# A change to a kernel

A Trainium2 kernel in Tile. Each change is traced through the code before it is run; then its result is given, and at the end why.

## The inputs

From the reference program:

~~~python
kernel_name = 'mk_decoder_postln_d1_seqx_r2_418d53'
~~~

The reference program's inputs, by name, type and shape:

~~~text
x: float32 [4, 1024, 512]
ctx_1024: float32 [4, 64, 512]
L0_attn_norm1_w: float32 [512]
L0_attn_norm2_w: float32 [512]
L0_attn_in_proj_w: float32 [2048, 512]
L0_attn_conv_w: float32 [1024, 1, 4]
L0_attn_conv_b: float32 [1024]
L0_attn_x_proj_w: float32 [64, 1024]
L0_attn_dt_proj_w: float32 [1024, 32]
L0_attn_dt_proj_b: float32 [1024]
L0_attn_A_log: float32 [1024, 16]
L0_attn_D: float32 [1024]
L0_attn_out_proj_w: float32 [512, 1024]
L0_attn_w1: float32 [2048, 512]
L0_attn_w2: float32 [2048, 512]
L0_attn_w3: float32 [512, 2048]
L0_xattn_Wq: float32 [512, 512]
L0_xattn_bq: float32 [512]
L0_xattn_Wk: float32 [512, 512]
L0_xattn_bk: float32 [512]
L0_xattn_Wv: float32 [512, 512]
L0_xattn_bv: float32 [512]
L0_xattn_Wo: float32 [512, 512]
L0_xattn_bo: float32 [512]
L0_xattn_w1: float32 [64, 3]
L0_xattn_b1: float32 [64]
L0_xattn_w2: float32 [64, 64]
L0_xattn_b2: float32 [64]
L0_xattn_w3: float32 [1, 64]
L0_xattn_b3: float32 [1]
L0_ffn_W: float32 [512, 512]
L0_ffn_b: float32 [512]
L0_ffn_R: float32 [8, 512]
L0_ffn_A: float32 [8, 16, 512]
L0_ffn_B: float32 [8, 512, 16]
~~~

## The kernel

This version passes the check below. Parts that the changes do not touch are left out, as marked.

~~~python
import math
from contextlib import ExitStack
import numpy as np
import concourse.bass as bass
import concourse.tile as tile
from concourse import mybir
from concourse.masks import make_identity
F32 = mybir.dt.float32
F32R = mybir.dt.float32r
I32 = mybir.dt.int32
AF = mybir.ActivationFunctionType
ALU = mybir.AluOpType
AX = mybir.AxisListType
PSUM = bass.MemoryType.PSUM
DRAM = bass.MemoryType.DRAM
P = 128
B, L, D = 4, 1024, 512
N = B * L
KD = D // P
DI, KI = 1024, 8
NS = 16
DTR = 32
T = 512
NT = T // P
NC = N // T
FF, KF = 2048, 16
# ... lines 27 to 53 left out
CP = {
# ... lines 55 to 82 left out
    "A": {
# ... lines 84 to 89 left out
        "project_add": [11.9255, 12.6361], "moments": [12.2801, 12.8953], "norm_r": 13.9379,
        "norm_x": [15.3091, 15.6071], "turn": [15.9897, 16.0545], "turn_hi": [16.6463, 16.7919],
# ... lines 92 to 95 left out
        "lora_add": [25.8719, 26.843], "moments2": [27.7427, 28.6662], "norm_r2": 29.8869,
        "norm_x2": [31.4522, 32.0695],
    },
    "V": -1.8160467800000006,
}
EARLY = ('load', 'keys', 'turn', 'turn_hi', 'turn_lo', 'query', 'query_add', 'query_hi', 'query_lo')
LATE = ('score', 'less_max', 'exps', 'sum', 'square', 'sum2')
DE = (1, 1, 1, 2, 3)
# ... lines 104 to 113 stand in the diff
    "f": (2, 2),
# ... lines 115 to 125 stand in the diff
V_N1, V_N2, V_CW, V_CB, V_DTB, V_D, V_BQ, V_BK = 0, 4, 8, 40, 48, 56, 64, 68
V_ALL = 72
def f32(t):
    return t.bitcast(F32)
def split(nc, hi, lo, x, eng=None):
    nc.scalar.copy(hi, x)
    (eng or nc.vector).tensor_tensor(lo, x, f32(hi), ALU.subtract)
def mm3(nc, ps, s, m, start, stop, **kw):
    nc.tensor.matmul(ps, s[0], m[0], start=start, stop=False, **kw)
    nc.tensor.matmul(ps, s[0], m[1], start=False, stop=False, **kw)
    nc.tensor.matmul(ps, s[1], m[0], start=False, stop=stop, **kw)
# ... lines 137 to 146 left out
def rsqrt_v(nc, pool, out, v, tag):
# ... lines 148 to 150 left out
    nc.vector.tensor_scalar(w.bitcast(I32), v.bitcast(I32), 1, None, ALU.logical_shift_right)
    nc.vector.tensor_scalar(
        r.bitcast(I32), w.bitcast(I32), -1.0, float(0x5F3759DF), ALU.mult, ALU.add
    )
    nc.vector.tensor_scalar(v, v, -0.5, None, ALU.mult)
    for i in range(3):
        nc.vector.tensor_tensor(w, r, r, ALU.mult)
        nc.vector.tensor_tensor(w, w, v, ALU.mult)
        nc.vector.scalar_tensor_tensor(out if i == 2 else r, w, 1.5, r, ALU.add, ALU.mult)
def rsqrt_p(nc, pool, out, v, tag):
# ... lines 161 to 169 stand in the diff
        nc.gpsimd.tensor_tensor(w, w, v, ALU.mult)
        nc.gpsimd.tensor_scalar(w, w, -0.5, 1.5, ALU.mult, ALU.add)
        nc.gpsimd.tensor_tensor(out if i == 2 else r, r, w, ALU.mult)
def moment(nc, pool, mv, x, tag):
    six = pool.tile([P, 6], F32, tag=tag + "six", name="six")
    nc.vector.bn_stats(six, x)
    nc.vector.bn_aggr(mv, six)
# ... lines 177 to 190 left out
def layer_norm(nc, pool, x, tag, rsqrt=rsqrt):
# ... lines 192 to 197 left out
    for t in range(n):
        nc.vector.tensor_scalar(
            x[:, t], x[:, t], mv[:, t, 0:1], r[:, t : t + 1], ALU.subtract, ALU.mult
# ... lines 201 to 203 left out
def steps(units):
    for u in units:
        u()
        yield
def weave(*streams):
    streams = list(streams)
    while streams:
        for s in list(streams):
            if next(s, streams) is streams:
                streams.remove(s)
def open_pool(tc, name, bufs, **kw):
    return tc.tile_pool(name=name, bufs=bufs, reuse_waits="tile", **kw)
# ... lines 216 to 220 left out
class InOrder:
    def __init__(self, tc, engine, last=None):
        self.tc, self.engine, self.last = tc, engine, {} if last is None else last
    def __getattr__(self, name):
# ... lines 225 to 229 left out
        def issue(*args, **kw):
            ins = f(*args, **kw)
            before = self.last.get(ins.ins.engine)
            if before is not None:
# ... lines 234 to 243 left out
class Slots:
    def __init__(self):
        self.now, self.due = 0, {}
    def at(self, d, phase, f, *args):
        self.due.setdefault((self.now + d, phase), []).append(lambda: f(*args))
    def run(self, phase):
        for f in self.due.pop((self.now, phase), ()):
            f()
def in_proj(nc, pp, w, at, xn):
    ps = pp.tile([P, T], F32, tag="mm", name="ps_in")
    for k in range(KD):
        s = slice(at, at + P)
        mm3(
# ... lines 257 to 260 left out
def put(nc, dr, c, jp, q, src):
    nc.sync.dma_start(dr["pk"][c][jp][:, :, q], src)
def mamba_in(tc, cn, a, dr, sx):
    pin = InOrder(tc, tc.nc)
    nc = pin
    ident, pvec = cn["ident"], cn["pvec"]
    slots = Slots()
    at, run = slots.at, slots.run
    with ExitStack() as ctx:
        up = sx.enter_context(open_pool(tc, "a_u", bufs=8, side="right"))
        pd = sx.enter_context(open_pool(tc, "a_pd", bufs=2, space=PSUM, side="right"))
        wp = ctx.enter_context(open_pool(tc, "a_w", bufs=1))
        xp = ctx.enter_context(open_pool(tc, "a_x", bufs=1))
        tp = ctx.enter_context(open_pool(tc, "a_t", bufs=2))
        sm = ctx.enter_context(open_pool(tc, "a_sm", bufs=2))
        pw = ctx.enter_context(open_pool(tc, "a_pw", bufs=2))
        qp = ctx.enter_context(open_pool(tc, "a_q", bufs=1, space=PSUM))
        pp = ctx.enter_context(open_pool(tc, "a_p", bufs=5, space=PSUM))
        wu = [wp.tile([P, KD, DI], F32R, tag=f"wu{i}", name=f"wu{i}") for i in range(2)]
        wz = [wp.tile([P, KD, DI], F32R, tag=f"wz{i}", name=f"wz{i}") for i in range(2)]
        wxp = [wp.tile([P, KI, P], F32R, tag=f"wxp{i}", name=f"wxp{i}") for i in range(2)]
        halo = wp.tile([P, KI, 3], F32, tag="halo", name="halo")
        wdt = up.tile([3 * DTR, DI], F32R, tag="wdt", name="wdt", bufs=1)
        def vec(at, n=1):
            return pvec[:, at : at + n]
        def load_in(w, base, half, engs):
            for k in range(KD):
                at = slice(base + half * 512, base + half * 512 + 512)
                s = slice(half * 512, half * 512 + 512)
# ... lines 290 to 293 left out
        def load_small(pool):
            nc = tc.nc
            for j in range(KI):
                w = pool.tile([P, DTR + 2 * NS], F32, tag="wx", name="wx", bufs=2)
# ... lines 298 to 301 left out
                    w[:, 0:DTR].unsqueeze(1).to_broadcast([P, 3, DTR]), 0.5, None, ALU.mult,
                )
                nc.vector.tensor_scalar(f[:, 96:112], w[:, 32:48], 0.25, None, ALU.mult)
                nc.vector.tensor_scalar(f[:, 112:128], w[:, 48:64], 0.5, None, ALU.mult)
                split(nc, wxp[0][:, j], wxp[1][:, j], f)
            w = pool.tile([3 * DTR, DI], F32, tag="wd", name="wd")
            for i in range(3):
# ... lines 309 to 316 stand in the diff
                for i, w in enumerate(("w1", "w2")):
                    later.append((a[w][:, k, at_f], dr["w12"][f][:, i, :, k]))
        class Weight:
            def __init__(self, src, dst):
                n = src.shape[-1]
                w = pw.tile([P, 512], F32, tag="pw", name="pw", bufs=2)[:, 0:n]
                nc.sync.dma_start(w, src)
                at(*AP["wh"], self.hi, w, n)
                at(*AP["wl"], self.lo, w, dst)
            def hi(self, w, n):
                self.pt = pw.tile([P, 2, 512], F32R, tag="pt", name="pt", bufs=1)[:, :, 0:n]
                nc.scalar.copy(self.pt[:, 0], w)
            def lo(self, w, dst):
                nc.gpsimd.tensor_tensor(self.pt[:, 1], w, f32(self.pt[:, 0]), ALU.subtract)
                nc.sync.dma_start(dst, f32(self.pt))
        class Step:
            def __init__(self, c):
                self.c, self.u, self.us, self.qr, self.xn = c, {}, {}, {}, ([], [])
                self.x = xp.tile([P, NT, D], F32, tag="x", name="x")
                nc.sync.dma_start(self.x, tokens(a["x"], c))
            def moments(self, t):
                if t == 0:
                    self.mv = sm.tile([P, NT, 2], F32, tag="nmv", name="mv")
# ... lines 340 to 346 left out
            def turn(self, k):
                ps = pp.tile([P, T], F32, tag="mm", name="ps_t")
                for t in range(NT):
                    nc.tensor.transpose(
                        ps[:, t * P : (t + 1) * P], self.x[:, t, k * P : (k + 1) * P], ident
# ... lines 352 to 354 left out
            def turn_hi(self, k, ps):
                for i in range(2):
                    self.xn[i].append(xp.tile([P, T], F32R, tag=f"xn{i}", name=f"xn{i}", bufs=6))
                nc.scalar.activation(self.xn[0][k], ps, AF.Copy, scale=vec(V_N1 + k))
            def turn_lo(self, k, ps):
                nc.vector.scalar_tensor_tensor(
                    self.xn[1][k], ps, vec(V_N1 + k), f32(self.xn[0][k]), ALU.mult, ALU.subtract
                )
            def conv(self, j):
                ps = in_proj(nc, pp, wu, j * P, self.xn)
# ... lines 365 to 372 left out
            def conv_start(self, j, ps, cv):
                cv.append(tp.tile([P, T], F32, tag="cv", name="cv", bufs=2))
# ... lines 375 to 381 left out
            def u_hi(self, j):
                self.us[j] = tp.tile([P, 2, T], F32R, tag="us", name="us", bufs=2)
                nc.scalar.copy(self.us[j][:, 0], self.u[j // 2][:, j % 2])
            def u_lo(self, j):
                us = self.us[j]
                nc.gpsimd.tensor_tensor(
                    us[:, 1], self.u[j // 2][:, j % 2], f32(us[:, 0]), ALU.subtract
                )
            def conv_taps(self, j, ps, cv):
# ... lines 391 to 397 left out
                if self.c % 2 == 0:
                    nc.scalar.copy(halo[:, j], ps[:, T - 3 :])
# ... lines 400 to 405 left out
            def conv_end(self, j, cv):
                u = self.u[j // 2][:, j % 2]
                nc.vector.scalar_tensor_tensor(u, u, 1.0, cv[0], ALU.add, ALU.mult)
                if j % 2:
                    put(nc, dr, self.c, j // 2, 2, self.u[j // 2])
            def x_proj(self, j):
# ... lines 412 to 414 left out
                mm3(
                    nc, self.xp, (wxp[0][:, j], wxp[1][:, j]), (us[:, 0], us[:, 1]),
                    j == 0, j == KI - 1,
                )
                if j == KI - 1:
                    at(1, 0, self.project)
                    at(1, 0, self.project_rest)
                    for b in range(KI):
                        at(*AP["b"][b], self.dt, b)
            def gate(self, j):
                ps = in_proj(nc, pp, wz, j * P, self.xn)
# ... lines 426 to 428 left out
            def gate_tanh(self, j, z, ps):
                z.append(tp.tile([P, T], F32, tag="z", name="z", bufs=2))
                nc.scalar.activation(z[0], ps, AF.Tanh, scale=0.5)
            def gate_end(self, j, z, ps):
                nc.vector.scalar_tensor_tensor(z[0], z[0], 1.0, ps, ALU.add, ALU.mult)
                nc.sync.dma_start(dr["pk"][self.c][j // 2][:, j % 2, 3], z[0])
            def project(self):
                self.pr = sp.tile([3 * DTR, T], F32R, tag="pr", name="pr", bufs=1)
                nc.scalar.copy(self.pr, self.xp[0:96])
                self.bc = sp.tile([P, T], F32, tag="bc", name="bc", bufs=1)
                nc.scalar.copy(self.bc, self.xp)
                nc.sync.dma_start(dr["b"][self.c], self.bc[96:112])
                at(2, 0, self.turn_c)
            def turn_c(self):
                ps = pp.tile([P, NT, P], F32, tag="mm", name="ps_c")
                for t in range(NT):
                    nc.tensor.transpose(ps[:, t], self.bc[:, t * P : (t + 1) * P], ident)
                at(0, 1, self.put_c, ps)
            def put_c(self, ps):
                ct = self.bc[:, 0 : NT * NS].rearrange("p (t n) -> p t n", n=NS)
                nc.scalar.copy(ct, ps[:, :, 112:128])
                nc.sync.dma_start(dr["c"][self.c], ct)
            def project_rest(self):
                nc.vector.tensor_tensor(
                    self.pr[32:64], self.xp[32:64], f32(self.pr[32:64]), ALU.subtract
                )
            def dt(self, j):
                g, i = divmod(j, 2 * 2)
# ... lines 457 to 467 left out
                if i == 2 * 2 - 1:
                    at(*AP["d4"], self.dt_log, g)
                    for jp in range(2):
                        at(*AP["d5"][jp], self.dt_sum, 2 * g + jp)
                        at(*AP["d6"][jp], self.dt_u, 2 * g + jp)
            def dt_add(self, e, r):
                nc.gpsimd.tensor_tensor(r, r, e[0], ALU.add)
            def dt_exp(self, j, ps, e, r):
                e.append(sp.tile([P, T], F32, tag="e", name="e", bufs=3))
# ... lines 477 to 480 left out
            def dt_round(self, e, q):
                (e,) = e
                nc.vector.tensor_scalar(q, e, 1.0, -1.0, ALU.add, ALU.add)
                nc.vector.tensor_tensor(e, e, q, ALU.subtract)
# ... lines 485 to 487 left out
            def pair(self, jp):
                return (t[:, jp % 2 * 2 : jp % 2 * 2 + 2] for t in self.qr[jp // 2])
            def dt_sum(self, jp):
                q, r = self.pair(jp)
                nc.vector.tensor_tensor(r, r, q, ALU.add)
                put(nc, dr, self.c, jp, 0, r)
            def dt_u(self, jp):
                q, r = self.pair(jp)
                nc.gpsimd.tensor_tensor(q, r, self.u.pop(jp), ALU.mult)
                put(nc, dr, self.c, jp, 1, q)
        def slot(c, j):
            run(0)
            if c < NC:
                now[0].conv(j)
            run(1)
            if c < NC:
                now[0].gate(j)
            run(2)
            if c < NC:
                if j == 0 and c + 1 < NC:
                    n = now[1] = Step(c + 1)
                    for t in range(NT):
# ... lines 510 to 514 left out
                if later and (c, j) >= WS:
                    Weight(*later.pop(0))
                if j == KI - 1:
                    now.pop(0)
                    now.append(None)
            run(3)
            slots.now += 1
        nc = tc.nc
        now = [Step(0), None]
        for t in range(NT):
            now[0].moments(t)
        now[0].scale()
        for t in range(NT):
            now[0].normed(t)
        for k in range(KD):
            now[0].turn(k)
            for d in range(2):
                for i in range(4):
                    run(i)
                slots.now += 1
        load_in(wu, 0, 0, [nc.vector])
        load_in(wu, 0, 1, [nc.vector, nc.gpsimd])
        with open_pool(tc, "a_ws", bufs=1) as ws:
            load_small(ws)
        sp = sx.enter_context(open_pool(tc, "a_sp", bufs=2, side="right"))
        nc = pin
        for c in range(NC):
            for j in range(KI):
# ... lines 543 to 545 left out
        assert not later
# ... lines 547 to 550 left out
    def rest():
        n = 12
        while slots.due:
            slot(NC, n)
            n += 1
            yield
    return rest()
def scan_mlp(tc, cn, a, dr, before, bx, then):
    pin = InOrder(tc, tc.nc)
    nc = pin
    ident = cn["ident"]
# ... lines 562 to 568 stand in the diff
        yp = sx.enter_context(open_pool(tc, "b_y", bufs=2))
# ... lines 570 to 576 stand in the diff
                self.g, self.n = divmod(k, NS)
                self.c, self.half = divmod(self.g, 2)
                self.first = self.c % (L // T) == 0
                self.da = {}
            def load(self, jp, q):
                pk = pks[self.g, jp, q] = kp.tile([P, 2, T], F32, tag=f"pk{q}", name=f"pk{q}")
                nc.sync.dma_start(pk, dr["pk"][self.c][2 * self.half + jp][:, :, q])
            def load_c(self):
                if self.half == 0:
                    cts[self.c] = bp.tile([P, NT, NS], F32, tag="c", name="c", bufs=2)
                    nc.sync.dma_start(cts[self.c], dr["c"][self.c])
            def load_b(self):
                bs[self.k] = bp.tile([P, 1, T], F32, tag="b", name="b")
                nc.sync.dma_start(
                    bs[self.k], dr["b"][self.c][self.n : self.n + 1].partition_broadcast(P)
                )
            def times_b(self, jp):
                if jp == 0:
                    self.hs = dp.tile([P, GJ, T], F32, tag="hs", name="hs")
                nc.gpsimd.tensor_tensor(
                    self.hs[:, 2 * jp : 2 * jp + 2], pks[self.g, jp, 1],
                    bs[self.k].to_broadcast([P, 2, T]), ALU.mult,
                )
            def exp(self, i):
                j = GJ * self.half + i
                self.da[i] = pd.tile([P, T], F32, tag="da", name="da")
                nc.scalar.activation(
                    self.da[i], pks[self.g, i // 2, 0][:, i % 2], AF.Exp,
                    scale=cn["aneg"][:, j, self.n : self.n + 1],
                )
            def scan(self, i):
                j, h = GJ * self.half + i, self.hs[:, i]
# ... lines 609 to 612 left out
            def carry(self):
                if self.first:
                    j = GJ * self.half
                    nc.scalar.copy(carry[:, j : j + GJ, self.n], self.hs[:, :, T - 1])
            def turn(self, t):
                self.ps = ph.tile([P, GJ, P], F32, tag="h", name="ps_h")
                for i in range(GJ):
                    nc.tensor.transpose(self.ps[:, i], self.hs[:, i, t * P : (t + 1) * P], ident)
            def times_c(self, t):
                c = cts[self.c][:, t, self.n : self.n + 1]
                ps = self.ps.rearrange("p i d -> p (i d)")
# ... lines 624 to 634 stand in the diff
            def load_uz(self, i, eng):
                jp, jj = divmod(GJ * self.half + i, 2)
                uz = uzs[self.g, i] = yp.tile([P, 2, T], F32, tag="uz", name="uz")
                eng.dma_start(uz, dr["pk"][self.c][jp][:, jj, 2:4])
            def end(self):
                for i in range(GJ):
# ... lines 641 to 655 stand in the diff
                nc.vector.scalar_tensor_tensor(
                    y[1], uzs[self.g, i][:, 0], cn["dhalf"][:, GJ * self.half + i :][:, 0:1], y[0],
                    ALU.mult, ALU.add,
# ... lines 659 to 673 stand in the diff
            for f in due.pop((now[0], phase), ()):
                f()
        class Mlp:
            def __init__(self, c):
                self.c = c
                self.h = xp.tile([P, NT, D], F32, tag="h", name="h", bufs=2)
                nc.sync.dma_start(self.h, tokens(a["x"], c))
                self.ws, self.ps, self.gs = {}, {}, {}
            def out_proj(self):
                self.ss = sm.tile([P, NT], F32, tag="ss", name="ss")
# ... lines 684 to 725 stand in the diff
            def norm_x(self, t):
                nc.scalar.activation(
                    self.hn[t], self.hn[t], AF.Copy, scale=self.r[:, t : t + 1]
                )
            def norm_add(self, t):
                nc.gpsimd.tensor_tensor(self.h[:, t], self.h[:, t], self.hn[t], ALU.add)
            def turns(self):
                yield from until(self.ready)
                for k in range(KD):
                    self.turn(k)
                    yield 1
            def turn(self, k):
# ... lines 738 to 741 left out
                ps = pp.tile([P, T], F32, tag="mm", name="ps_t")
                for t in range(NT):
                    nc.tensor.transpose(
                        ps[:, t * P : (t + 1) * P],
                        self.hn[t][:, k * P : (k + 1) * P], ident,
                    )
                at(*NP["u"], self.turn_hi, k, ps)
                at(*NP["l"], self.turn_lo, k, ps)
# ... lines 750 to 752 left out
            def turn_lo(self, k, ps):
                w = cn["pvec"][:, V_N2 + k : V_N2 + k + 1]
                nc.vector.scalar_tensor_tensor(
                    self.xn[1][:, k], ps, w, f32(self.xn[0][:, k]), ALU.mult, ALU.subtract
                )
            def product(self, f, i):
                if i == 0:
                    w3 = wp.tile([P, 2, D], F32R, tag="w3", name="w3", bufs=6)
                    nc.sync.dma_start(f32(w3), dr["w3"][f])
                    self.ws[f] = w3
# ... lines 763 to 766 left out
                w = wp.tile([P, 2, KD, P], F32R, tag="w12", name="w12")
                nc.sync.dma_start(
                    f32(w), dr["w12"][f // 4][:, i, :, :, f % 4 * P : (f % 4 + 1) * P]
                )
                self.ps[f, i] = pp.tile([P, T], F32, tag="mm", name="ps_ab")
                for k in range(KD):
                    mm3(
# ... lines 774 to 776 left out
                    if k < KD - 1:
                        yield 1
                for s in range(2) if i == 0 else range(2, 5):
                    at(*NP["g"][s], self.gate, f, s)
                yield 1
            def gate(self, f, i):
# ... lines 783 to 785 left out
                elif i == 1:
# ... lines 787 to 789 left out
                elif i == 2:
                    nc.vector.tensor_tensor(g, g, self.ps[f, 1], ALU.mult)
                elif i == 3:
                    nc.scalar.copy(s[:, 0], g)
                else:
                    nc.gpsimd.tensor_tensor(s[:, 1], g, f32(s[:, 0]), ALU.subtract)
            def out(self, q):
                fs = range(q * FG, (q + 1) * FG)
                if q == KF // FG - 1:
                    self.end()
                for t in range(NT):
                    s = slice(t * P, (t + 1) * P)
                    ps = pp.tile([P, D], F32, tag="mm", name="ps_m")
                    for f in fs:
                        g, w3 = self.gs[f][1], self.ws[f]
                        mm3(
                            nc, ps, (g[:, 0, s], g[:, 1, s]), (w3[:, 0], w3[:, 1]),
                            f == fs[0], f == fs[-1],
                        )
                        if f == fs[-1]:
                            at(*NP["f"], self.sum_x, t, ps)
                            if q == KF // FG - 1:
                                at(*NP["m"], self.end_moment, t)
                                if t == NT - 1:
                                    at(*NP["q"], self.end_r)
# ... lines 815 to 829 stand in the diff
                    yield from other.turns()
                else:
                    yield from until(now[0] + 4)
                yield from self.out(KF // FG - 1)
                return other
            def sum_x(self, t, ps):
                nc.vector.scalar_tensor_tensor(
                    self.h[:, t], ps, 0.5, self.h[:, t], ALU.mult, ALU.add
                )
            def end(self):
                self.mv = sm.tile([P, NT, 2], F32, tag="nmv", name="mv")
                self.r = sm.tile([P, NT], F32, tag="nrs", name="ln_r")
                self.nb = sm.tile([P, NT], F32, tag="nb", name="nb")
            def end_moment(self, t):
                moment(nc, sm, self.mv[:, t], self.h[:, t], "n")
            def end_r(self):
                eng, rsqrt = (nc.vector, rsqrt_v) if self.c == NC - 1 else (nc.gpsimd, rsqrt_p)
                v = sm.tile([P, NT], F32, tag="nv", name="ln_v")
# ... lines 848 to 851 left out
            def end_x(self, t):
# ... lines 853 to 862 left out
                if t == NT - 1:
                    nc.sync.dma_start(tokens(dr["x1"][self.c], 0), self.h)
        n = NC * 2 * NS
        all_steps = [Step(k) for k in range(n)]
        due, now = {}, [0]
        def step(k):
            return all_steps[k] if 0 <= k < n else None
# ... lines 870 to 877 stand in the diff
                    after.load(jp, i)
                if (k % NS, q) == (8, 0):
                    after.load_c()
            if q == 1 and this and this.n == 12:
                this.load_uz(0, nc.sync)
                this.load_uz(1, nc.sync)
            if before:
# ... lines 885 to 887 left out
            run(1)
            other()
            run(2)
# ... lines 891 to 893 left out
            if ahead:
                ahead.exp((q + 2) % GJ)
            if before:
                before.times_c(q)
                if q == GJ - 1 and before.n == NS - 1:
                    before.end()
            if nxt and q < 2:
                nxt.times_b(q)
            run(3)
            now[0] += 1
        for jp in range(2):
# ... lines 905 to 911 stand in the diff
        for i in range(2):
            step(0).exp(i)
        for k in range(2 * NS):
            for q in range(GJ):
                quarter(k, q, lambda: q % 2 or next(before, None))
        assert next(before, 0) == 0
        bx.close()
        wp = ctx.enter_context(open_pool(tc, "b_w", bufs=5, side="right"))
        xp = ctx.enter_context(open_pool(tc, "b_x", bufs=1, side="right"))
        gp = ctx.enter_context(open_pool(tc, "b_g", bufs=2, side="right"))
        sm = ctx.enter_context(open_pool(tc, "b_sm", bufs=2, side="right"))
        pp = ctx.enter_context(open_pool(tc, "b_p", bufs=3, space=PSUM, side="right"))
        def until(slot):
            while now[0] < slot:
                yield 0
# ... lines 927 to 929 left out
                had[0] += rate
                while had[0] >= 1:
                    had[0] -= 1
                    if not next(gen, 0):
                        had[0] = 0.0
            return go
        def first(mlp):
# ... lines 937 to 943 stand in the diff
                mlp = yield from mlp.run((lambda: Mlp(c + 1)) if c < NC - 2 else None)
        def last():
            mlp = Mlp(NC - 1)
            yield from first(mlp)
            yield from mlp.run()
        gen = stream()
        m = paced(gen, 1.9)
        for k in range(2 * NS, n + 2):
            for q in range(GJ):
                quarter(k, q, m)
        def alone(gen, rate=2):
            more = True
            while more is not None or due:
                run(0)
                run(1)
# ... lines 959 to 962 left out
                run(2)
                run(3)
                now[0] += 1
                if now[0] % 2:
                    yield
        for _ in alone(gen):
            pass
        sx.close()
        weave(alone(last()), then(pin, pp))
class Attention:
    TA = 256
    def __init__(self, tc, cn, a, dr, out):
        self.tc, self.nc, self.cn, self.a, self.dr, self.out = tc, tc.nc, cn, a, dr, out
        self.events, self.done, self.pn, self.pa, self.count = [], {}, None, None, 0
    def pool(self, ctx, name, bufs, **kw):
        return ctx.enter_context(open_pool(self.tc, name, bufs, **kw))
    def constants(self, cp):
# ... lines 980 to 1003 left out
        for r in (0, 32):
            nc.vector.tensor_copy(
                self.back[r : r + 16].rearrange("p a (b c) -> p (a b) c", c=DK),
                self.cn["ident"][r : r + 16, r : r + 16].unsqueeze(2).to_broadcast([16, H, DK]),
            )
        nc.gpsimd.memset(f32(self.kbd), 0.0)
    def start(self, ctx, pin, mm):
        self.pin, self.mm = pin, mm
        nc, a, dr, pvec = self.nc, self.a, self.dr, self.cn["pvec"]
        cp = self.pool(ctx, "c_c", 1)
        self.wq = wq = [cp.tile([P, KD, D], F32R, tag=f"wq{i}", name=f"wq{i}") for i in range(2)]
# ... lines 1015 to 1019 left out
        for _ in range(7):
            yield
        with ExitStack() as kx:
            kv = self.pool(kx, "c_kv", 1)
            ctx2 = kv.tile([P, KD, B, 2, SK], F32, tag="ctx2", name="ctx2")
            wk = kv.tile([P, KD, D], F32, tag="wk", name="wk")
            wv = kv.tile([P, KD, D], F32, tag="wv", name="wv")
            bv = kv.tile([P, D], F32, tag="bv", name="bv")
# ... lines 1028 to 1039 left out
            yield
            for hb in range(4):
                ps = mm.tile([P, T], F32, tag="mm", name="ps_k")[:, 0 : B * SK]
# ... lines 1043 to 1052 left out
                for i in range(2):
                    nc.sync.dma_start(dr["k"][:, :, i, hb], f32(ks[:, i]))
                nc.vector.tensor_reduce(self.ksum[:, hb], kf, AX.X, ALU.add)
                if hb % 2:
                    yield
            for b in range(B):
                ps = mm.tile([P, T], F32, tag="mm", name="ps_v")
# ... lines 1060 to 1064 left out
                vf = kv.tile([P, D], F32, tag="vf", name="vf", bufs=2)
                nc.vector.tensor_tensor(vf, ps, bv, ALU.add)
                vs = kv.tile([P, 2, D], F32R, tag="vs", name="vs", bufs=2)
                split(nc, vs[:, 0], vs[:, 1], vf)
                nc.sync.dma_start(dr["v"][b], f32(vs))
                yield
            for k in range(KD):
                load_split(nc, kv, wq[0][:, k], wq[1][:, k], a["wq"][:, k], nc.gpsimd)
            yield
        wp = self.pool(ctx, "c_vp", 1)
        self.vpd = wp.tile([P, 2, H // 2, P], F32R, tag="vp", name="vp")
# ... lines 1076 to 1087 left out
        for n in range(11 * 4 + 8):
            self.emit(n)
            yield
        self.emit()
    def rest(self, ctx):
        nc, a = self.tc.nc, self.a
        self.sp.append(self.pool(ctx, "c_sp1", 1, space=PSUM))
# ... lines 1095 to 1097 left out
        wp = self.pool(ctx, "c_w", 1)
        self.wo = [wp.tile([P, KD, D], F32R, tag=f"wo{i}", name=f"wo{i}") for i in range(2)]
        self.fb = wp.tile([P, D], F32, tag="fb", name="fb")
        self.bo = wp.tile([P, D], F32, tag="bo", name="bo")
        self.w1 = [
            wp.tile([P, KD, ER + E + 256], F32R, tag=f"w1{i}", name=f"w1{i}") for i in range(2)
        ]
        self.w2 = [wp.tile([P, KD, 256], F32R, tag=f"w2{i}", name=f"w2{i}") for i in range(2)]
        self.wb = [wp.tile([P, D], F32R, tag=f"wb{i}", name=f"wb{i}") for i in range(2)]
# ... lines 1107 to 1126 left out
    def at(self, pos, f, *args):
        self.count += 1
        self.events.append((pos, self.count, f, args))
    def emit(self, upto=None):
        now = sorted(e for e in self.events if upto is None or e[0] < upto)
# ... lines 1132 to 1137 left out
    def register(self, o, table, at, names=None):
# ... lines 1139 to 1154 left out
    def run(self):
        for i in range(4, 16):
            S = Scores(self, i) if i > 4 else self.early[4]
            at = 10.0 * (i - 4) - 18.96831769
            self.register(S, CP["S"], at, LATE if i == 4 else None)
            if i % 4 == 3:
                self.register(S, CP["E"], at)
        for i in range(16):
            self.register(Attend(self, i), CP["A"], 10.0 * i)
            if i % 4 == 0 and i:
                self.at(10.0 * i + CP["V"], self.values, i // 4)
        self.emit()
class Scores:
    def __init__(self, att, i):
        self.att, self.i, self.b = att, i, i // 4
        self.pc, self.e, self.ps, self.pq, self.qf = {}, {}, {}, {}, {}
# ... lines 1171 to 1192 left out
        ps = (att.pa or att.mm).tile([P, 2, 256], F32, tag="mm", name="ps_x")
# ... lines 1194 to 1199 left out
        self.ps[h] = ps
# ... lines 1201 to 1257 left out
        ps = self.pc.pop(n)
# ... lines 1259 to 1297 left out
    def features(self):
        att, nc = self.att, self.att.pin
        self.pf = (
            att.pn.tile([P, 4, H], F32, tag="num", name="ps_e")
            if att.pn
            else att.mm.tile([P, 4, H], F32, tag="mm", name="ps_e")
# ... lines 1304 to 1345 left out
class Norm:
# ... lines 1347 to 1350 left out
    def norm_r(self):
# ... lines 1352 to 1360 left out
    def norm_x(self, t):
# ... lines 1362 to 1365 left out
class Attend(Norm):
    def __init__(self, att, i):
        self.att, self.i = att, i
        self.et, self.nums, self.ps, self.pt, self.ef, self.num = {}, {}, {}, {}, {}, {}
# ... lines 1370 to 1380 left out
        ps = self.pt[hb] = att.pa.tile([P, 2, 256], F32, tag="mm", name="ps_d")
# ... lines 1382 to 1424 left out
    def numerators(self, h):
# ... lines 1426 to 1428 left out
        nc.scalar.copy(self.nums[h], self.num.pop(h))
# ... lines 1430 to 1433 left out
    def invert_hi(self):
        att = self.att
        self.rr = att.ep.tile([48, 256], F32R, tag="rr", name="rr", bufs=1)
        att.pin.scalar.copy(self.rr, self.rc)
    def invert_lo(self):
        rr, rc = self.rr, self.rc
        self.att.pin.gpsimd.tensor_tensor(rr[32:48], rc[32:48], f32(rr[32:48]), ALU.subtract)
    def spread(self, h):
        att, nc = self.att, self.att.pin
        ps = self.ps[h] = att.pa.tile([P, 2, 256], F32, tag="mm", name="ps_rep")
# ... lines 1444 to 1448 left out
    def heads_hi(self, h):
# ... lines 1450 to 1454 left out
        nc.scalar.copy(self.ah[0][:, 2 * h : 2 * h + 2], self.nums[h])
    def heads_lo(self, h):
        hi, lo = (x[:, 2 * h : 2 * h + 2] for x in self.ah)
        self.att.pin.gpsimd.tensor_tensor(lo, self.nums.pop(h), f32(hi), ALU.subtract)
    def project(self, t):
        att, nc = self.att, self.att.pin
        ps = self.ps["o", t] = att.pa.tile([P, D], F32, tag="mm", name="ps_o")
        ts = slice(t * P, (t + 1) * P)
        for k in range(KD):
            mm3(
                nc, ps, (self.ah[0][:, k, ts], self.ah[1][:, k, ts]),
                (att.wo[0][:, k], att.wo[1][:, k]), k == 0, k == KD - 1,
# ... lines 1467 to 1470 left out
    def turn(self, h):
        att, nc = self.att, self.att.pin
        ps = self.ps["t", h] = att.pa.tile([P, 2, 256], F32, tag="mm", name="ps_t")
        for q in range(2):
            for t in range(2):
                nc.tensor.transpose(
                    ps[:, q, t * P : (t + 1) * P],
                    self.x[:, t, (2 * h + q) * P : (2 * h + q + 1) * P], att.cn["ident"],
                )
    def turn_hi(self, h):
# ... lines 1481 to 1485 left out
        nc.scalar.copy(self.xr[0][:, 2 * h : 2 * h + 2], self.ps["t", h])
    def turn_lo(self, h):
        hi, lo = (x[:, 2 * h : 2 * h + 2] for x in self.xr)
        self.att.pin.vector.tensor_tensor(lo, self.ps.pop(("t", h)), f32(hi), ALU.subtract)
# ... lines 1490 to 1492 left out
    def dense(self, n):
        att, nc = self.att, self.att.pin
        t, half = divmod(n, 2)
        if half == 0:
            self.p0[t] = att.pa.tile([P, T], F32, tag="mm", name="ps_b0")
            self.p1[t] = att.pa.tile([P, T], F32, tag="mm", name="ps_b1")
        s = slice(t * P, (t + 1) * P)
        m = ER + E + 256
        for k in range(2 * half, 2 * half + 2):
            xk = (self.xr[0][:, k, s], self.xr[1][:, k, s])
            at = k == 0, k == KD - 1
            mm3(nc, self.p0[t][:, 0:m], xk, (att.w1[0][:, k], att.w1[1][:, k]), *at)
            mm3(nc, self.p1[t][:, 0:256], xk, (att.w2[0][:, k], att.w2[1][:, k]), *at)
    def dense_low(self, t):
# ... lines 1507 to 1509 left out
        att.pin.scalar.copy(self.low[:, t], self.p0[t][:, 0 : ER + E])
# ... lines 1511 to 1516 left out
    def route1(self):
# ... lines 1518 to 1522 left out
        nc.vector.tensor_tensor(self.gate, logits, self.per_token(self.t4), ALU.subtract)
    def route2(self):
        self.att.pin.scalar.activation(self.gate, self.gate, AF.Exp)
    def route3(self):
# ... lines 1527 to 1531 left out
        other = gate.unsqueeze(2).to_broadcast([P, 2, E, E])
# ... lines 1533 to 1535 left out
        nc.vector.tensor_tensor(gt, other, own, ALU.is_gt)
        nc.vector.tensor_tensor(eq, other, own, ALU.is_equal)
# ... lines 1538 to 1555 left out
    def turn_g(self):
        att, nc = self.att, self.att.pin
        self.pg = att.pa.tile([P, 2, P], F32, tag="mm", name="ps_gh")
        for t in range(2):
            nc.tensor.transpose(self.pg[:, t], self.low[:, t, 0:ER], att.cn["ident"])
# ... lines 1561 to 1564 left out
    def lora(self, t):
        att, nc = self.att, self.att.pin
        ps = self.ps["l", t] = att.pa.tile([P, D], F32, tag="mm", name="ps_lo")
        mm3(nc, ps, (self.gh[0][:, t], self.gh[1][:, t]), att.wb, True, True)
# ... lines 1569 to 1573 left out
    def norm_r2(self):
        self.norm_r()
    def norm_x2(self, t):
        self.norm_x(t)
        if t:
            self.att.nc.sync.dma_start(tokens(self.att.out, self.i, 256), self.x)
def build(tc, a, out):
    nc = tc.nc
    with ExitStack() as ctx:
        cp = ctx.enter_context(open_pool(tc, "const", bufs=1))
        hp = ctx.enter_context(tc.tile_pool(name="dram", bufs=1, space=DRAM))
# ... lines 1585 to 1587 left out
        cn["ident"] = cp.tile([P, P], F32, tag="ident", name="ident")
        make_identity(nc, cn["ident"])
        cn["aneg"] = cp.tile([P, KI, NS], F32, tag="aneg", name="aneg")
        nc.sync.dma_start(cn["aneg"], a["a_log"])
        nc.scalar.activation(cn["aneg"], cn["aneg"], AF.Exp)
        nc.vector.tensor_scalar(cn["aneg"], cn["aneg"], -1.0, None, ALU.mult)
        cn["dhalf"] = cp.tile([P, KI], F32, tag="dhalf", name="dhalf")
        nc.vector.tensor_scalar(cn["dhalf"], pvec[:, V_D : V_D + KI], 0.5, None, ALU.mult)
# ... lines 1596 to 1602 stand in the diff
                [dram(f"pk{c}{j}", [P, 2, 4, T], F32) for j in range(KI // 2)]
                for c in range(NC)
            ],
            "xn": [dram(f"xn{c}", [P, 2, KD, T], F32) for c in range(NC)],
# ... lines 1607 to 1613 stand in the diff
            "v": [dram(f"v{b}", [P, 2, D], F32) for b in range(B)],
            "x1": [dram(f"x1{c}", [T, D], F32) for c in range(NC)],
        }
        bx = ctx.enter_context(ExitStack())
        before = mamba_in(tc, cn, a, dr, bx)
        att = Attention(tc, cn, a, dr, out)
        scan_mlp(tc, cn, a, dr, before, bx, lambda pin, mm: att.start(ctx, pin, mm))
        att.rest(ctx)
        att.run()
# ... lines 1623 to 1626 left out
def layout(i):
    i = {k: np.asarray(v) for k, v in i.items()}
    at, xa, ff = "L0_attn_", "L0_xattn_", "L0_ffn_"
    arrays = {
        "x": i["x"].reshape(N, D),
        "ctxT": _rows(i["ctx_1024"].reshape(B * SK, D).T),
        "pvec": np.concatenate(
            [
                _vec(i[k])
                for k in (
                    at + "norm1_w", at + "norm2_w", at + "conv_w", at + "conv_b", at + "dt_proj_b",
                    at + "D", xa + "bq", xa + "bk",
# ... lines 1639 to 1646 left out
        "w_out": _rows(i[at + "out_proj_w"].T),
        "w1": _rows(i[at + "w1"].T),
        "w2": _rows(i[at + "w2"].T),
        "w3": _rows(i[at + "w3"].T),
# ... lines 1651 to 1653 left out
        "wo": _rows(i[xa + "Wo"].T),
# ... lines 1655 to 1657 left out
        "tw2": np.concatenate(
            [i[xa + "w2"].T, i[xa + "b1"][:, None], i[xa + "b2"][:, None], i[xa + "w3"].T], axis=1
# ... lines 1660 to 1663 left out
        "war": _rows(np.concatenate([i[ff + "A"].reshape(E * R, D), i[ff + "R"]]).T),
        "wb": i[ff + "B"].transpose(0, 2, 1).reshape(E * R, D),
    }
    return {k: np.ascontiguousarray(v) for k, v in arrays.items()}
def kernel(**inputs):
    import concourse.bacc as bacc
    from concourse.bass_utils import run_bass_kernel_spmd
# ... lines 1671 to 1677 left out
    out = nc.dram_tensor("out_0_dram", (N, D), F32, kind="ExternalOutput").ap()
# ... lines 1679 to 1681 left out
    return r.results[0]["out_0_dram"].reshape(B, L, D)
~~~

## The check

Each version is built for the chip and then run in the instruction-level simulator with its race detector on. The run must end, and the outputs must be finite and agree with the reference within bounds. A version can fail by a data race, a semaphore race, a deadlock, NaN or inf, wrong values, a read of memory that it has not written, or a refusal by the build. The simulator fills memory that was never written with NaN and refuses most reads of bytes that still belong to an earlier tile. Tile gives a tile its slot at its first write; tiles of one tag take their slots in the order in which the code first writes them, while other ready work may be reordered; a deadlock over slots is found when the kernel is built. The race detector takes semaphore waits and drains, with what follows from them, as order. Queue order serves between TensorE's matmuls and transposes, except in the row-tile case below; on another engine it does not order a compute instruction's write after an earlier compute instruction's read, whatever the distance. It also counts as data races, when nothing orders them, two engines on one PSUM bank and 32-partition quadrant, reads included; two matmuls from different row tiles of one tiling mode into one bank and quadrant; and two Pool instructions in which different Q7 cores both read or both write the same 16 partitions, the cores being counted from each operand's start partition. A wait on an engine's compute instruction covers its earlier compute instructions. Most reads of SBUF or PSUM bytes last written under another tensor's name are refused, padding included.

## Change 1, to the kernel above

~~~diff
--- before.py
+++ after.py
@@ -104,10 +104,10 @@
 NP = {
     "h": (2, 2),
     "s": (3, 3),
-    "a": (4, 3),
-    "r": (4, 3),
-    "x": [(7, 3), (7, 3), (8, 3), (8, 3)],
-    "t": 10,
+    "r": (4, 0),
+    "a": (4, 2),
+    "x": [(6, 1), (6, 1), (7, 1), (7, 1)],
+    "t": 8,
     "u": (1, 2),
     "l": (1, 3),
     "g": [(1, 2), (2, 3), (1, 3), (2, 3), (3, 3)],
@@ -115,11 +115,12 @@
     "m": (3, 2),
     "q": (4, 3),
     "z": [(9, 3), (9, 3), (10, 3), (10, 3)],
-    "e": [(1, 1), (2, 2), (3, 3), (5, 3), (7, 3)],
+    "e": [(1, 1), (2, 2), (3, 3)],
 }
 LOADS = {(8, 0): [(0, 1), (0, 0)], (14, 1): [(1, 1)], (15, 0): [(1, 0)]}
 FG = 4
 AS = (4, 7, 10, 13)
+JS = (14, 15)
 H, DK, SK = 16, 32, 64
 E, R = 8, 16
 ER = E * R
@@ -161,9 +162,8 @@
     shape = list(out.shape)
     r = pool.tile(shape, F32, tag=tag + "r", name="rs_r")
     w = pool.tile(shape, F32, tag=tag + "w", name="rs_w")
-    nc.vector.tensor_scalar(w.bitcast(I32), v.bitcast(I32), 1, None, ALU.logical_shift_right)
-    nc.vector.tensor_scalar(
-        r.bitcast(I32), w.bitcast(I32), -1.0, float(0x5F3759DF), ALU.mult, ALU.add
+    nc.gpsimd.tensor_scalar(
+        r.bitcast(I32), v.bitcast(I32), -0.5, float(0x5F3759DF), ALU.mult, ALU.add
     )
     for i in range(3):
         nc.gpsimd.tensor_tensor(w, r, r, ALU.mult)
@@ -309,8 +309,7 @@
                 nc.sync.dma_start(w[32 * i : 32 * i + 32], a["w_dt"])
             nc.scalar.copy(wdt, w)
             nc.vector.tensor_tensor(wdt[64:96], w[64:96], f32(wdt[64:96]), ALU.subtract)
-        later = [(a["w_out"][:, j], dr["wout"][j]) for j in range(KI)]
-        later += [(a["w3"][:, f], dr["w3"][f]) for f in range(KF)]
+        later = [(a["w3"][:, f], dr["w3"][f]) for f in range(KF)]
         for f in range(KF // 4):
             at_f = slice(f * 4 * P, (f + 1) * 4 * P)
             for k in range(KD):
@@ -562,7 +561,7 @@
     GJ = 4
     with ExitStack() as ctx, ExitStack() as sx:
         kp = sx.enter_context(open_pool(tc, "b_k", bufs=3))
-        bp = sx.enter_context(open_pool(tc, "b_b", bufs=4))
+        bp = sx.enter_context(open_pool(tc, "b_b", bufs=3))
         cp = sx.enter_context(open_pool(tc, "b_c", bufs=1))
         dp = sx.enter_context(open_pool(tc, "b_d", bufs=3))
         ap = sx.enter_context(open_pool(tc, "b_acc", bufs=8))
@@ -570,7 +569,7 @@
         pd = sx.enter_context(open_pool(tc, "b_pd", bufs=2, space=PSUM))
         ph = sx.enter_context(open_pool(tc, "b_ph", bufs=3, space=PSUM))
         carry = cp.tile([P, KI, NS], F32, tag="carry", name="carry")
-        pks, bs, cts, accs, uzs = {}, {}, {}, {}, {}
+        pks, bs, cts, accs, hcs, uzs = {}, {}, {}, {}, {}, {}
         class Step:
             def __init__(self, k):
                 self.k = k
@@ -624,11 +623,14 @@
                 if self.n == 0:
                     acc = accs[self.g, t] = ap.tile([P, GJ * P], F32, tag="acc", name="acc")
                     nc.scalar.activation(acc, ps, AF.Copy, scale=c)
-                elif self.n in AS:
+                elif self.n in AS + JS:
                     acc = accs[self.g, t]
-                    hc = yp.tile([P, GJ * P], F32, tag="hc", name="hc", bufs=3)
+                    hc = yp.tile([P, GJ * P], F32, tag="hc", name="hc", bufs=8)
                     nc.scalar.activation(hc, ps, AF.Copy, scale=c)
-                    at(1, 3, nc.gpsimd.tensor_tensor, acc, acc, hc, ALU.add)
+                    if self.n in AS:
+                        at(1, 3, nc.gpsimd.tensor_tensor, acc, acc, hc, ALU.add)
+                    else:
+                        hcs.setdefault((self.g, t), []).append(hc)
                 else:
                     acc = accs[self.g, t]
                     nc.vector.scalar_tensor_tensor(acc, ps, c, acc, ALU.mult, ALU.add)
@@ -641,15 +643,18 @@
                     y = []
                     for e, f in zip(
                         NP["e"],
-                        (self.turn_back, self.add_u, self.times_z, self.y_hi, self.y_lo),
+                        (self.turn_back, self.add_u, self.times_z),
                     ):
                         at(e[0] + 3 * i, e[1], f, i, y)
             def turn_back(self, i, y):
                 ps = ph.tile([P, NT, P], F32, tag="h", name="ps_y")
                 for t in range(NT):
-                    nc.tensor.transpose(
-                        ps[:, t], accs[self.g, t][:, i * P : (i + 1) * P], ident
-                    )
+                    parts = [accs[self.g, t], *hcs[self.g, t]]
+                    for x in parts:
+                        nc.tensor.matmul(
+                            ps[:, t], x[:, i * P : (i + 1) * P], ident, is_transpose=True,
+                            start=x is parts[0], stop=x is parts[-1],
+                        )
                 y.append(ps.rearrange("p i d -> p (i d)"))
             def add_u(self, i, y):
                 y.append(yp.tile([P, T], F32, tag="y", name="y", bufs=3))
@@ -659,15 +664,10 @@
                 )
             def times_z(self, i, y):
                 nc.gpsimd.tensor_tensor(y[1], y[1], uzs.pop((self.g, i))[:, 1], ALU.mult)
+                jp, jj = divmod(GJ * self.half + i, 2)
+                at(1, 3, nc.scalar.dma_start, dr["y"][self.c][jp][:, jj], y[1])
                 if i < 2:
                     at(1, 3, self.load_uz, i + 2, nc.scalar)
-            def y_hi(self, i, y):
-                y.append(yp.tile([P, 2, T], F32R, tag="ys", name="ys"))
-                nc.scalar.copy(y[2][:, 0], y[1])
-            def y_lo(self, i, y):
-                jp, jj = divmod(GJ * self.half + i, 2)
-                nc.gpsimd.tensor_tensor(y[2][:, 1], y[1], f32(y[2][:, 0]), ALU.subtract)
-                nc.sync.dma_start(dr["y"][self.c][jp][:, jj], f32(y[2]))
         def at(d, phase, f, *args):
             due.setdefault((now[0] + d, phase), []).append(lambda: f(*args))
         def run(phase):
@@ -684,42 +684,39 @@
                 self.r = sm.tile([P, NT], F32, tag="nr", name="nr")
                 hn = [gp.tile([P, 2, T], F32R, tag="gs", name="hn", bufs=6) for i in range(2)]
                 self.hn = [f32(hn[t // 2][:, t % 2]) for t in range(NT)]
-                for half in range(2):
-                    js = range(4 * half, 4 * half + 4)
-                    ys, ws = {}, {}
-                    for j in js:
-                        ys[j] = wp.tile([P, 2, T], F32R, tag="w12", name="wy")
-                        nc.sync.dma_start(f32(ys[j]), dr["y"][self.c][j // 2][:, j % 2])
-                        ws[j] = wp.tile([P, 2, D], F32R, tag="w3", name="wo", bufs=6)
-                        nc.sync.dma_start(f32(ws[j]), dr["wout"][j])
-                    for t in range(NT):
-                        s = slice(t * P, (t + 1) * P)
-                        ps = pp.tile([P, D], F32, tag="mm", name="ps_o")
-                        for j in js:
-                            mm3(
-                                nc, ps, (ys[j][:, 0, s], ys[j][:, 1, s]),
-                                (ws[j][:, 0], ws[j][:, 1]), j == js[0], j == js[-1],
-                            )
-                            if j == js[-1]:
-                                at(*NP["h"], self.norm_h, t, ps, half)
-                                if half:
-                                    at(*NP["s"], self.norm_sq, t)
-                                    at(*NP["a"], self.norm_add, t)
-                                if half and t == NT - 1:
-                                    at(*NP["r"], self.norm_r)
-                                    for e in range(NT):
-                                        at(*NP["x"][e], self.norm_x, e)
-                                    self.ready = now[0] + NP["t"]
-                            yield 1
-            def norm_h(self, t, ps, half):
+                ys, ws = [], []
+                for jp in range(KI // 2):
+                    ys.append(f32(wp.tile([P, 2, T], F32R, tag="w12", name="wy")))
+                    nc.sync.dma_start(ys[jp], dr["y"][self.c][jp])
+                    ws.append(f32(wp.tile([P, 2, D], F32R, tag="w3", name="wo", bufs=6)))
+                    nc.sync.dma_start(ws[jp], a["w_out"][:, 2 * jp : 2 * jp + 2])
+                for t in range(NT):
+                    ps = pp.tile([P, D], F32, tag="mm", name="ps_o")
+                    for j in range(KI):
+                        jp, jj = divmod(j, 2)
+                        nc.tensor.matmul(
+                            ps, ys[jp][:, jj, t * P : (t + 1) * P], ws[jp][:, jj],
+                            start=j == 0, stop=j == KI - 1,
+                        )
+                        if j == KI - 1:
+                            at(*NP["h"], self.norm_h, t, ps)
+                            at(*NP["s"], self.norm_sq, t)
+                            at(*NP["a"], self.norm_add, t)
+                            if t == NT - 1:
+                                at(*NP["r"], self.norm_r)
+                                for e in range(NT):
+                                    at(*NP["x"][e], self.norm_x, e)
+                                self.ready = now[0] + NP["t"]
+                        yield 1
+            def norm_h(self, t, ps):
                 nc.vector.scalar_tensor_tensor(
-                    self.hn[t], ps, 0.5, self.hn[t] if half else self.h[:, t], ALU.mult, ALU.add
+                    self.hn[t], ps, 0.5, self.h[:, t], ALU.mult, ALU.add
                 )
             def norm_sq(self, t):
                 sq = gp.tile([P, D], F32, tag="g", name="sq")
                 nc.scalar.activation(sq, self.hn[t], AF.Square, accum_out=self.ss[:, t : t + 1])
             def norm_r(self):
-                nc.vector.tensor_scalar(
+                nc.gpsimd.tensor_scalar(
                     self.ss, self.ss, 1.0 / D, 1e-5, ALU.mult, ALU.add
                 )
                 rsqrt_p(nc, sm, self.r, self.ss, "n")
@@ -815,15 +812,16 @@
                                     for e in range(NT):
                                         at(*NP["z"][e], self.end_x, e)
                         yield 1
-            def run(self, start=None, at_f=14):
+            def run(self, start=None, at_f=13):
                 other = None
                 for f in range(KF):
                     if f == at_f and start:
                         other = start()
-                        yield from until(GJ * 2 * NS * (other.c + 1) + 15)
-                        yield from other.out_proj()
+                        yield from until(GJ * 2 * NS * (other.c + 1) + 17)
                     for i in range(2):
                         yield from self.product(f, i)
+                        if other and f == at_f and i == 0:
+                            yield from other.out_proj()
                     if f % FG == 0 and f:
                         yield from self.out(f // FG - 1)
                 if other:
@@ -870,8 +868,8 @@
         def quarter(k, q, other):
             before, this, nxt = (step(i) for i in (k - 1, k, k + 1))
             run(0)
-            if q == 0 and step(k + 3):
-                step(k + 3).load_b()
+            if q == 0 and step(k + 2):
+                step(k + 2).load_b()
             after = step(k - k % NS + NS)
             if after and (k % NS, q) in LOADS:
                 for jp, i in LOADS[k % NS, q]:
@@ -905,7 +903,7 @@
             for i in range(2):
                 step(0).load(jp, i)
         step(0).load_c()
-        for k in range(3):
+        for k in range(2):
             step(k).load_b()
         for jp in range(2):
             step(0).times_b(jp)
@@ -937,7 +935,7 @@
             yield from mlp.out_proj()
             yield from mlp.turns()
         def stream():
-            yield from until(GJ * 2 * NS + 15)
+            yield from until(GJ * 2 * NS + 17)
             mlp = Mlp(0)
             yield from first(mlp)
             for c in range(NC - 1):
@@ -1596,7 +1594,6 @@
         def dram(name, shape, dt):
             return hp.tile(shape, dt, tag=name, name=name)
         dr = {
-            "wout": [dram(f"wout{j}", [P, 2, D], F32) for j in range(KI)],
             "w3": [dram(f"w3{f}", [P, 2, D], F32) for f in range(KF)],
             "w12": [dram(f"w12{f}", [P, 2, 2, KD, 4 * P], F32) for f in range(KF // 4)],
             "pk": [
@@ -1607,7 +1604,7 @@
             "b": [dram(f"b{c}", [NS, T], F32) for c in range(NC)],
             "c": [dram(f"c{c}", [P, NT, NS], F32) for c in range(NC)],
             "y": [
-                [dram(f"y{c}{j}", [P, 2, 2, T], F32) for j in range(KI // 2)]
+                [dram(f"y{c}{j}", [P, 2, T], F32) for j in range(KI // 2)]
                 for c in range(NC)
             ],
             "k": dram("k", [P, B, 2, 4, SK], F32),
~~~

### Trace

1. The diff in order.
 - `NP`: norm timings move; `"e"` loses two stages. `JS = (14, 15)` is new.
 - `rsqrt_p`: shift and seed merge into one Pool `tensor_scalar`.
 - `later` loses eight `wout` entries.
 - Tag `b` goes from 4 to 3 slots, with loads at k+2.
 - `hc` goes from 3 to 8 slots; tag `ys` goes away; new dictionary `hcs`.
 - `turn_back`: three accumulating transposes per `t`, in one `ps_y` bank.
 - `times_z`: stores `y[1]` from the ACT queue.
 - `out_proj`: plain fp32, tags `w12`, `w3`, `mm`; `norm_r` on Pool.
 - `run`: `at_f=13`, `out_proj` between the two products. The `until` offset becomes 17.
 - DRAM: `wout` is gone; `y` becomes [P,2,T].

2. B rows. Before the loop `range(2)` loads b0 and b1. At k=0 q=0 b2 is loaded and `nxt`=1 reads `bs[1]` at q=0,1. At k=50, b52 is loaded and b51 is read. At the end `step(k + 2)` is None past n-1. Live rows are k+1 and k+2, plus row k draining: three slots suffice. Every `bs` key is written before its read.

3. `hc` slots. Each group makes 4 tiles at each n of 4, 7, 10, 13, 14, 15, thus 24. Those of n=13 are freed by the Pool add at (1,3). Those of 14 and 15 number 8 and stay until `turn_back`. Does n=15 starve? The n=14 tiles take four slots and n=15 takes the four of n=13, whose adds are queued already. The next group's first `hc` is at n=4, at least 17 slots after `end`, while the last `turn_back` is at 1+9 = +10. No cycle. Accumulators number 4 per group in 8 slots, unchanged.

4. Are the `hcs` entries complete? `times_c(q)` for n=14 and n=15 appends one each per t; `end` runs after `times_c(3)` of n=15. The list has exactly two entries, both written by ACT. The n=13 Pool add into `acc` precedes the transposes and is a tracked dependency.

5. Accumulation in `turn_back`. For t=0, `start` is on `acc` and the two `hc` follow without it. The Trainium skill's PSUM page says `first_mm` clears the bits of the whole bank on the written quadrants, not the data, and that an fp32 transpose sets its bits. At t=1 the start clears t=0's bits, but that group has already ended, and its data stays. Within one t no other start intervenes. The page denies accumulation only to transposes of 1- or 2-byte elements; these are fp32 in and out. Operand order is data stationary, identity moving, as a transpose needs. Sum = acc + hc14 + hc15, which is the old value. What remains is whether the builder and simulator accept accumulation in this mode; no printed line denies it.

6. y to DRAM. `end` runs at slot 128(c+1)+3 for half 1. For i=3, `times_z` comes at +12, that is 128(c+1)+15 phase 3, and the store at +16 phase 3. The reader waits for `until(... + 17)`. So every store is issued in the code before its load, and the DRAM tile dependency adds the wait. The offset 17 fits exactly. For the last chunk `alone(gen)` empties `due` before `sx.close()` and `last()`. Tag `y` holds 3 slots; each tile lives from 2+3i to 4+3i, so they suffice. Indices: the store goes to `[jp][:, jj]` and the load takes [P,2,T] with j = 2jp+jj, matching `w_out[:, 2jp:2jp+2]`.

7. `out_proj` slots. At f=13 after `product(13,0)`: tag `w3` holds f=12 and f=13, since `out(2)` has consumed 8 to 11; plus four `wo` gives 6 of 6. Tag `w12` (5 slots): four `wy` plus the finished product's one gives 5. `product(13,1)` then waits only for released tiles. `gs`: 12, 13, two `hn`, 14, 15 make 6 of 6; `hn` frees after `other.turns()`, before `out(3)`. `h` needs two of two. Sizes: 4 KiB for all of the `w3` and `w12` tiles.

8. Tag `g`, 2 slots (if the left-out gate line uses that tag). g of f=13 is held across all of `out_proj`, while four `sq` tiles pass. Would `sq` of t=1 need the held slot? Slots come from a free pool; `sq` of t=0 is free once its own activation ends, so each `sq` follows on the other slot. g(13) waits for `product(13,1)`, which needs no later `sq` slot. Under strict rotation this would be a cycle through the ACT order; the free-pool rule closes it.

9. PSUM `mm`, 3 banks: `ps[13,0]` is read by gates 0 and 1 at (1,2) and (2,3), soon after its product, so it does not outlive that. Each `ps_o` is read at (2,2). One bank per fp32 [P,512] output, start at j=0 and stop at j=7.

10. Norm order, last t at slot s: `norm_h` (s+2,2), `norm_sq` (s+3,3), `norm_r` (s+4,0), `norm_add` (s+4,2), `norm_x` (s+6,1) and (s+7,1), turns from s+8. All four `ss` columns precede `norm_r`. The add still reads unscaled `hn`, as before. `hn = 0.5*ps + h` equals the earlier two-step sum.

11. Pool seed. `v` bits times -0.5 plus the constant, in fp32: about 0x5F3759DF - i/2, differing from the shift only by rounding, which three Newton steps absorb. All operands are SBUF. `w` is written first by `tensor_tensor(w, r, r)`, so nothing unwritten is read. `ss` is SBUF too.

12. Space: `hc` +5×2 KiB, `ys` -2×4 KiB, `b` -2 KiB: net 0. PSUM pools keep their 2+3+3 banks. `later` has 32 entries instead of 40, so `assert not later` is easier. The printed uses of `wout` are all removed.

13. Weighing: no ordering, slot or index fault follows. The riskiest new access is the accumulating fp32 transpose into `ps_y`, closed by the start and stop pattern with bits set by fp32 transposes; next is `sq` beside the held g, closed by free-pool slots. The forecast is that the version passes.

Verdict before the run: it passes the check (chance of passing: 77 in 100).

### Result

The version passed the check.

## Why change 1 passed

A near version produced NaN or inf:

~~~text
NonfiniteError: y03_152 has 65536 nan elements, 50%
~~~

From that version to this one:

~~~diff
--- before.py
+++ after.py
@@ -818,5 +818,5 @@
                     if f == at_f and start:
                         other = start()
-                        yield from until(GJ * 2 * NS * (other.c + 1) + 15)
+                        yield from until(GJ * 2 * NS * (other.c + 1) + 17)
                     for i in range(2):
                         yield from self.product(f, i)
@@ -936,5 +936,5 @@
             yield from mlp.turns()
         def stream():
-            yield from until(GJ * 2 * NS + 15)
+            yield from until(GJ * 2 * NS + 17)
             mlp = Mlp(0)
             yield from first(mlp)
~~~

The place most easily broken is the hand-over of y through DRAM. For half 1 of chunk c, `end` runs at slot 128(c+1)+3. `at(e[0] + 3 * i, ...)` puts `times_z` for i=3 at 128(c+1)+15, phase 3, and its `at(1, 3, nc.scalar.dma_start, ...)` issues the store at 128(c+1)+16, phase 3. The new `out_proj` issues all four loads of `dr["y"]` at once, between `run(1)` and `run(2)`. With `+ 17` those of chunk 0 come one slot after the last store, so Tile sees write before read and adds the wait. With `+ 15` the load of pair 3 is traced before the store, and even before `times_z` of i=3, so there is no earlier write to wait for.

The near message fits in numbers. `y03` is chunk 0, pair 3, of 128×2×512 = 131072 elements. The 65536 NaN elements, 50%, are its `jj` = 1 half, which only i=3 writes. Chunk 0 is gated in `stream()`; the line in `run` gates chunks 1 to 6 by the same offset, but there the four yields of `product(f, 0)` stand between the gate and `out_proj`, which at `paced(gen, 1.9)` puts the loads at least two slots later. The rule comes from the code (slot arithmetic and trace order) and from the check's statement that never-written memory is NaN. Before the change `+ 15` was enough because `js` of the second half was loaded only after the first half's four groups.

On a chip. No chip run of this version is shown, and a pass in the simulator leaves that open.

The trace in hindsight. Step 6 decided it: it counts the last store at +16, phase 3, and the load at +17, and the near run confirms that arithmetic.

Step 12 is false where it says "`later` has 32 entries instead of 40": the w12 loops give 4×4×2 = 32, to which 16 `w3` entries are added, so 48 instead of 56.

The result settles the doubt in step 5, whether accumulating fp32 transposes are accepted by the build and simulator. Step 8 rested on left-out gate lines and on the free-pool reading of slots; the pass shows no cycle there. Step 13 ranked the transposes and `sq` as riskiest and left out the y hand-over that the near version broke.

To carry over. When a change moves a DRAM load to an earlier point of a hand-scheduled stream, or delays its store, count the slot and phase of the last store and of the first load, since Tile makes a read wait for a write only when the code issues the write first.
